# Adjacency masks moved to GpSimd, and the final expert sum rebuilt from transposes and Vector adds

A Trainium2 kernel in raw Bass, reviewed for correctness before it was run.

## The reference

~~~python
import numpy as np
import jax
import jax.numpy as jnp
def _softmax(x, axis=-1):
    return jax.nn.softmax(x, axis=axis)
def _gelu(x):
    return jax.nn.gelu(x, approximate=True)
def _silu(x):
    return jax.nn.silu(x)
def _sigmoid(x):
    return jax.nn.sigmoid(x)
def _layernorm(x, axis=-1, eps=1e-05):
    m = jnp.mean(x, axis=axis, keepdims=True)
    v = jnp.var(x, axis=axis, keepdims=True)
    return (x - m) / jnp.sqrt(v + eps)
def _scatter_add(tgt, idx, src, axis=0):
    return tgt.at[idx].add(src)
def _segment_sum(src, seg, n):
    return jax.ops.segment_sum(src, seg, n)
kernel_name = 'mk_adj_ffn_d2_adj_r2_b73b27'
def setup_inputs(seed: int=0):
    np.random.seed(seed)
    _w = jnp.asarray
    def _rec_inputs():
        import jax
        import jax.numpy as jnp
        _gk = jax.random.key(seed)
        x = -0.001547 + 1.001 * jax.random.normal(jax.random.fold_in(_gk, 1), (512, 128), jnp.float32)
        _w = (1.0 + jnp.arange(512, dtype=jnp.float32)) ** (-0.5)
        _w = _w / _w.mean()
        _pij = jnp.clip(0.03125 * _w[:, None] * _w[None, :], 0.0, 1.0)
        _a = jax.random.uniform(jax.random.fold_in(_gk, 2), (512, 512)) < _pij
        adj = _a.astype(jnp.int32)
        return (x, adj)
    x, adj = _rec_inputs()
    def _L0_gnn_setup():
        import jax, jax.numpy as jnp
        import numpy as np
        BT, BN, D, H = (512, 512, 128, 8)
        DH = D // H
        key = jax.random.key(seed)
        ks = jax.random.split(key, 16)
        s = 1.0 / np.sqrt(D)
        return {'h_target': jax.random.normal(ks[0], (BT, D), jnp.float32), 'h_neigh': jax.random.normal(ks[1], (BN, D), jnp.float32), 'adjacency': jax.random.randint(ks[2], (BT, BN), 0, 2, jnp.int32), 'edge_types': jax.random.randint(ks[3], (BT, BN), 0, 2, jnp.int32), 'Wq': jax.random.normal(ks[4], (D, D), jnp.float32) * s, 'bq': jnp.zeros((D,), jnp.float32), 'Wk': jax.random.normal(ks[5], (D, D), jnp.float32) * s, 'bk': jnp.zeros((D,), jnp.float32), 'Wv': jax.random.normal(ks[6], (D, D), jnp.float32) * s, 'bv': jnp.zeros((D,), jnp.float32), 'Wo': jax.random.normal(ks[7], (D, D), jnp.float32) * s, 'bo': jnp.zeros((D,), jnp.float32), 'E': jax.random.normal(ks[8], (2, D), jnp.float32)}
    _L0_gnn_all = _L0_gnn_setup()
    _L0_gnn_in = {k: v for k, v in _L0_gnn_all.items() if k in ('h_neigh', 'Wq', 'bq', 'Wk', 'bk', 'Wv', 'bv', 'Wo', 'bo', 'E')}
    del _L0_gnn_all
    def _L0_ffn_setup():
        import jax, jax.numpy as jnp
        import numpy as np
        C = 128
        HID = 512
        E = 8
        TEMP = 1.0
        key = jax.random.key(seed)
        ks = jax.random.split(key, 7)
        x = jax.random.normal(ks[0], (8, 8192, C), dtype=jnp.float32)
        W1 = jax.random.normal(ks[1], (C, HID), dtype=jnp.float32) * 0.02
        b1 = jnp.zeros((HID,), dtype=jnp.float32)
        Wg = jax.random.normal(ks[2], (HID, E), dtype=jnp.float32) * 0.02
        bg = jnp.zeros((E,), dtype=jnp.float32)
        Wd = jax.random.normal(ks[3], (E, HID, C), dtype=jnp.float32) * 0.02
        bd = jnp.zeros((E, C), dtype=jnp.float32)
        return {'x': x, 'W1': W1, 'b1': b1, 'Wg': Wg, 'bg': bg, 'Wd': Wd, 'bd': bd}
    _L0_ffn_all = _L0_ffn_setup()
    _L0_ffn_in = {k: v for k, v in _L0_ffn_all.items() if k in ('W1', 'b1', 'Wg', 'bg', 'Wd', 'bd')}
    del _L0_ffn_all
    def _L1_gnn_setup():
        import jax, jax.numpy as jnp
        import numpy as np
        N, D, H = (4096, 128, 128)
        KEEP_RATIO = 0.5
        TEMP = 1.0
        COS_EPS = 0.0001
        NEG = -9000000000000000.0
        def _cos_normalize(x):
            n = jnp.linalg.norm(x, axis=-1, keepdims=True)
            return x / jnp.maximum(n, COS_EPS)
        key = jax.random.key(seed)
        k1, k2, k3, k4 = jax.random.split(key, 4)
        features = jax.random.normal(k1, (N, D), dtype=jnp.float32)
        adj = jax.random.randint(k2, (N, N), 0, 2, dtype=jnp.int32)
        Wq = jax.random.normal(k3, (H, D), dtype=jnp.float32) * 0.001
        Wk = jax.random.normal(k4, (H, D), dtype=jnp.float32) * 0.001
        return {'features': features, 'adj': adj, 'Wq': Wq, 'Wk': Wk}
    _L1_gnn_all = _L1_gnn_setup()
    _L1_gnn_in = {k: v for k, v in _L1_gnn_all.items() if k in ('Wq', 'Wk')}
    del _L1_gnn_all
    def _L1_ffn_setup():
        import jax, jax.numpy as jnp
        import numpy as np
        TOP_K = 2
        key = jax.random.key(seed)
        ks = jax.random.split(key, 4)
        B, L, D, H, E = (8, 2048, 128, 512, 8)
        s = 0.02
        return {'x': jax.random.normal(ks[0], (B, L, D), jnp.float32), 'Wg': jax.random.normal(ks[1], (D, E), jnp.float32) * s, 'bg': jnp.zeros((E,), jnp.float32), 'W1': jax.random.normal(ks[2], (E, D, H), jnp.float32) * s, 'b1': jnp.zeros((E, H), jnp.float32), 'W2': jax.random.normal(ks[3], (E, H, D), jnp.float32) * s, 'b2': jnp.zeros((E, D), jnp.float32)}
    _L1_ffn_all = _L1_ffn_setup()
    _L1_ffn_in = {k: v for k, v in _L1_ffn_all.items() if k in ('Wg', 'bg', 'W1', 'b1', 'W2', 'b2')}
    del _L1_ffn_all
    return {'x': x, 'adj': adj, 'L0_gnn_h_neigh': _L0_gnn_in['h_neigh'], 'L0_gnn_Wq': _L0_gnn_in['Wq'], 'L0_gnn_bq': _L0_gnn_in['bq'], 'L0_gnn_Wk': _L0_gnn_in['Wk'], 'L0_gnn_bk': _L0_gnn_in['bk'], 'L0_gnn_Wv': _L0_gnn_in['Wv'], 'L0_gnn_bv': _L0_gnn_in['bv'], 'L0_gnn_Wo': _L0_gnn_in['Wo'], 'L0_gnn_bo': _L0_gnn_in['bo'], 'L0_gnn_E': _L0_gnn_in['E'], 'L0_ffn_W1': _L0_ffn_in['W1'], 'L0_ffn_b1': _L0_ffn_in['b1'], 'L0_ffn_Wg': _L0_ffn_in['Wg'], 'L0_ffn_bg': _L0_ffn_in['bg'], 'L0_ffn_Wd': _L0_ffn_in['Wd'], 'L0_ffn_bd': _L0_ffn_in['bd'], 'L1_gnn_Wq': _L1_gnn_in['Wq'], 'L1_gnn_Wk': _L1_gnn_in['Wk'], 'L1_ffn_Wg': _L1_ffn_in['Wg'], 'L1_ffn_bg': _L1_ffn_in['bg'], 'L1_ffn_W1': _L1_ffn_in['W1'], 'L1_ffn_b1': _L1_ffn_in['b1'], 'L1_ffn_W2': _L1_ffn_in['W2'], 'L1_ffn_b2': _L1_ffn_in['b2']}
def reference(x, adj, L0_gnn_h_neigh, L0_gnn_Wq, L0_gnn_bq, L0_gnn_Wk, L0_gnn_bk, L0_gnn_Wv, L0_gnn_bv, L0_gnn_Wo, L0_gnn_bo, L0_gnn_E, L0_ffn_W1, L0_ffn_b1, L0_ffn_Wg, L0_ffn_bg, L0_ffn_Wd, L0_ffn_bd, L1_gnn_Wq, L1_gnn_Wk, L1_ffn_Wg, L1_ffn_bg, L1_ffn_W1, L1_ffn_b1, L1_ffn_W2, L1_ffn_b2):
    import jax
    import jax.numpy as jnp
    def _L0_gnn_ref(h_target, h_neigh, adjacency, edge_types, Wq, bq, Wk, bk, Wv, bv, Wo, bo, E):
        import jax, jax.numpy as jnp
        import numpy as np
        BT, BN, D, H = (512, 512, 128, 8)
        DH = D // H
        Bt, d = h_target.shape
        Bn = h_neigh.shape[0]
        msg = h_neigh[None, :, :] + E[edge_types]
        q = (h_target @ Wq.T + bq).reshape(Bt, H, DH)
        k = (msg @ Wk.T + bk).reshape(Bt, Bn, H, DH)
        v = (msg @ Wv.T + bv).reshape(Bt, Bn, H, DH)
        scores = jnp.einsum('bhd,bnhd->bhn', q, k) / np.sqrt(DH).astype(np.float32)
        mask = adjacency[:, None, :] == 0
        scores = jnp.where(mask, jnp.float32(-1000000000.0), scores)
        attn = jax.nn.softmax(scores, axis=-1)
        attn = jnp.where(mask, jnp.float32(0.0), attn)
        out = jnp.einsum('bhn,bnhd->bhd', attn, v).reshape(Bt, d)
        return out @ Wo.T + bo
    def _L0_ffn_ref(x, W1, b1, Wg, bg, Wd, bd):
        import jax, jax.numpy as jnp
        import numpy as np
        C = 128
        HID = 512
        E = 8
        TEMP = 1.0
        orig_shape = x.shape
        xf = x.reshape(-1, orig_shape[-1])
        H = jax.nn.gelu(xf @ W1 + b1, approximate=False)
        probs = jax.nn.softmax((H @ Wg + bg) / TEMP, axis=-1)
        assign = jnp.argmax(probs, axis=-1)
        out = jnp.zeros_like(xf)
        for e in range(Wd.shape[0]):
            y = H @ Wd[e] + bd[e]
            sel = (assign == e)[:, None]
            out = out + jnp.where(sel, probs[:, e:e + 1] * y, 0.0)
        return out.reshape(orig_shape)
    def _L1_gnn_ref(features, adj, Wq, Wk):
        import jax, jax.numpy as jnp
        import numpy as np
        N, D, H = (4096, 128, 128)
        KEEP_RATIO = 0.5
        TEMP = 1.0
        COS_EPS = 0.0001
        NEG = -9000000000000000.0
        def _cos_normalize(x):
            n = jnp.linalg.norm(x, axis=-1, keepdims=True)
            return x / jnp.maximum(n, COS_EPS)
        Qn = _cos_normalize(features @ Wq.T)
        Kn = _cos_normalize(features @ Wk.T)
        raw_att = Kn @ Qn.T
        att = jnp.where(adj > 0, raw_att, NEG) * TEMP
        att = jax.nn.softmax(att, axis=1)
        prop_fea = att @ features
        adj_mask = (jnp.sum(adj, axis=1) > 0).astype(features.dtype)[:, None]
        prop_fea = adj_mask * prop_fea + (1.0 - adj_mask) * features
        return (1.0 - KEEP_RATIO) * prop_fea + KEEP_RATIO * features
    def _L1_ffn_ref(x, Wg, bg, W1, b1, W2, b2):
        import jax, jax.numpy as jnp
        import numpy as np
        TOP_K = 2
        B, L, D = x.shape
        E = W1.shape[0]
        xf = x.reshape(-1, D)
        gate_logits = xf @ Wg + bg
        top_w, top_i = jax.lax.top_k(gate_logits, TOP_K)
        top_w = jax.nn.softmax(top_w, axis=-1)
        w_dense = jnp.sum(jax.nn.one_hot(top_i, E, dtype=xf.dtype) * top_w[..., None], axis=1)
        out = jnp.zeros_like(xf)
        for e in range(E):
            h = jax.nn.gelu(xf @ W1[e] + b1[e], approximate=False)
            out = out + w_dense[:, e:e + 1] * (h @ W2[e] + b2[e])
        return out.reshape(B, L, D)
    x = x + _L0_gnn_ref(_layernorm(x, axis=-1), L0_gnn_h_neigh, adj, adj, L0_gnn_Wq, L0_gnn_bq, L0_gnn_Wk, L0_gnn_bk, L0_gnn_Wv, L0_gnn_bv, L0_gnn_Wo, L0_gnn_bo, L0_gnn_E)
    x = x + _L0_ffn_ref(_layernorm(x, axis=-1)[None], L0_ffn_W1, L0_ffn_b1, L0_ffn_Wg, L0_ffn_bg, L0_ffn_Wd, L0_ffn_bd)[0]
    x = x + _L1_gnn_ref(_layernorm(x, axis=-1), adj, L1_gnn_Wq, L1_gnn_Wk)
    x = x + _L1_ffn_ref(_layernorm(x, axis=-1)[None], L1_ffn_Wg, L1_ffn_bg, L1_ffn_W1, L1_ffn_b1, L1_ffn_W2, L1_ffn_b2)[0]
    return x
_drawn_inputs = setup_inputs
def setup_inputs(seed=0):
    import zlib
    import numpy as np
    out = dict(_drawn_inputs(seed))
    spreads = {'L0_gnn_bq': (0.0, 0.461),
     'L0_gnn_bk': (0.0, 2.0),
     'L0_gnn_bv': (0.0, 0.1),
     'L0_gnn_bo': (0.0, 0.1),
     'L0_ffn_b1': (0.0, 0.8),
     'L0_ffn_bg': (0.0, 0.608),
     'L0_ffn_bd': (0.0, 0.8),
     'L1_ffn_bg': (0.0, 0.334),
     'L1_ffn_b1': (0.0, 0.8),
     'L1_ffn_b2': (0.0, 0.548)}
    factors = {'L0_ffn_W1': 8.0,
     'L0_ffn_Wg': 7.129,
     'L0_ffn_Wd': 8.0,
     'L1_gnn_Wq': 64.0,
     'L1_gnn_Wk': 64.0,
     'L1_ffn_W1': 3.45,
     'L1_ffn_W2': 3.19}
    for name, (base, spread) in spreads.items():
        noise = np.random.default_rng([zlib.crc32(name.encode()), seed]).standard_normal(out[name].shape)
        drawn = base * np.exp(spread * noise) if base else spread * noise
        out[name] = jnp.asarray(drawn.astype(out[name].dtype))
    for name, factor in factors.items():
        out[name] = (out[name] * factor).astype(out[name].dtype)
    return out
~~~

## The kernel before

This version passed the check below.

Parts that the change does not touch are left out, as marked.

~~~python
from contextlib import ExitStack
import concourse.bass as bass
from concourse import mybir
F32 = mybir.dt.float32
F32R = mybir.dt.float32r
BF16 = mybir.dt.bfloat16
I32 = mybir.dt.int32
U32 = mybir.dt.uint32
ALU = mybir.AluOpType
ACT = mybir.ActivationFunctionType
AX = mybir.AxisListType.X
P = 128
N = 512
T = N // P
D = 128
H = 8
DH = D // H
PAIRS = H // 2
GROUPS = H // 4
HID = 512
KT = HID // P
E = 8
EH = E // 2
LN_EPS = 1e-5
COS_EPS = 1e-4
MASKED = -(2.0 ** 100)
LEAST_MAX = -(2.0 ** 60)
LEAST_SUM = 1e-30
BLOCK = 32
ONES_COL = DH
EARLY = {}
LATE = {}
# ... lines 33 to 38 left out
N_EARLY = _place(EARLY, [("e1", 1), ("bk0", 2), ("bq0", 1), ("bk", 1), ("bq", 1), ("hnT", N), ("wk0", 2 * P),
                         ("ident", P), ("wq0", P), ("wk", D), ("wq", D), ("hb1", KT), ("fb1", E * KT),
                         ("wv", 2 * P)])
N_LATE = _place(LATE, [("wo", D), ("w1", HID), ("wg0", KT * E), ("wkq", 2 * D), ("wg1", E), ("sel", E * P)])
ROWS = {}
N_ROWS = _place(ROWS, [("bv", 2 * P), ("bo", D), ("bg0", E), ("bg1", E), ("iota", E)])
N_CHUNKS = 2 * KT + 2 * E
WD_CHUNKS = 2 * KT
SLOTS = 12
STAGES = 4
POWERS = [("ln1", T), ("ln2a", 2), ("ln2b", 2), ("f0", 1), ("f1", 1), ("f2", 1), ("f3", 1),
          ("ln4a", 2), ("ln4b", 2)]
POWER = {}
N_POWERS = _place(POWER, POWERS)
POWER_NO = {name: i for i, (name, _) in enumerate(POWERS)}
PROJ = {"k0": 2, "k1": 3, "q0": 5, "k": 6, "q": 7}
PROJ_NO = {name: i for i, name in enumerate(PROJ)}
V_BANKS = [2, 3]
MT_BANKS = [4, 5, 7, 3]
A_LEAD = 3
STACK_DMAS = 9
WARM0 = 10
EARLY_SPLITS = 4
def build(nc, x, adj, early, late, rows, bd, b2, chunks, out):
    with ExitStack() as ctx:
        def sb(name, shape, dt=F32):
            return ctx.enter_context(nc.sbuf_tensor(name, shape, dt))
        def sem(name):
            return ctx.enter_context(nc.semaphore(name))
        ps = ctx.enter_context(nc.psum_tensor("ps", [P, 8, 512], F32))
# ... lines 69 to 154 left out
        def r_(name):
            return rows_sb[:, ROWS[name][0]:ROWS[name][1]]
        def tok(t):
            return slice(t * P, (t + 1) * P)
        ident = e_("ident")
        names = """ld_x ld_base ld_all ld_keys ld_wv ld_late ld_rows ld_bias st_out
            mask_made msg_made identb_made sel_made ln1 ln2 ln4 fr
            pr_mm pr_hi pr_lo v_mm v_made xT1_tr xT1 mt_tr mt_made
            sa rowmax negm_made nm_tr nm_in sb_mm exp1 pv1 o_copied o_tr o_normed
            at_tr at_copied op_mm x1_made xT2_tr xT2 h0_mm h0_act h0_hi h0_lo lg0_mm lg0_shift lg0_exp gate0
            gm2 combined xc_made
            lone_made diag_made f_tr f_copied kq_mm q_copied kq_ss kq_max kq_root kq_normed kq_tr kq_copied at2_mm exp2 pv2 x3_made
            xT4_tr xT4_hi xT4_lo xT4 y_half h_mm h_act h_hi_s h_hi_a gateT_made h_lo_s y_mm lg1_mm lg1_d lg1_tanh gate1
            w_tr w_st wb_mm wb_made part_made acc_made fin_mm out_made
            power_in power_out split wd_free w1_free w2_free chain_v chain_g pool_chain zeroed zeroed_k zeroed_w ones_made wg_hi wg_made wg1_hi wg1_made bd_hi bd_made ld_bd lg1_copied lg1_tr fs_made lg0_copied lg0_tr warmed stat_made""".split()
        S = {n: sem(n) for n in names}
        ld_adj = [sem(f"ld_adj{t}") for t in range(T)]
        stacked = [sem(f"stacked{p}") for p in range(PAIRS)]
        ld_stage = [sem(f"ld_stage{i}") for i in range(STAGES)]
        block = ctx.enter_context(nc.Block())
        old, new = slice(0, (T - 1) * P), slice((T - 1) * P, N)
        def half_cols(i):
            return slice(2 * i * P, 2 * (i + 1) * P)
        def chunk_free(eng, c):
            old = c - SLOTS
            if old < 0:
                return
            if old < WD_CHUNKS:
                eng.wait_ge(S["gm2"], 2 * T)
            elif (old - WD_CHUNKS) % 2 == 0:
                eng.wait_ge(S["h_mm"], KT * ((old - WD_CHUNKS) // 2 + 1))
            else:
                eng.wait_ge(S["y_mm"], (old - WD_CHUNKS) // 2 + 1)
        @block.sync
        def _(sp):
            sp.dma_start(x_sb[:, :, :], x.rearrange("(t p) d -> p t d", p=P)).then_inc(S["ld_x"], 16)
            c = early_cols("e1", "wk0")
            sp.dma_start(early_sb[:, c], early[:, c]).then_inc(S["ld_keys"], 16)
            c = early_cols("ident", "wq0")
            sp.dma_start(early_sb[:, c], early[:, c]).then_inc(S["ld_base"], 16)
            c = early_cols("wk", "fb1")
            sp.dma_start(early_sb[:, c], early[:, c]).then_inc(S["ld_all"], 16)
            adj_t = adj.rearrange("(t p) n -> t p n", p=P)
            sp.dma_start(adj_sb[:, 0, :], adj_t[0]).then_inc(ld_adj[0], 16)
            c = early_cols("wv", "wv")
            sp.dma_start(early_sb[:, c], early[:, c]).then_inc(S["ld_wv"], 16)
            for t in range(1, T):
                sp.dma_start(adj_sb[:, t, :], adj_t[t]).then_inc(ld_adj[t], 16)
            def stack(dst, src, p):
                sp.dma_start(dst.bitcast(F32), src.bitcast(F32)).then_inc(stacked[p], 16)
            for p in range(1, PAIRS):
                for part_, blocks in ((proj_hi, (0, 2)), (proj_lo, (1,))):
                    sp.wait_ge(S["pr_hi" if part_ is proj_hi else "pr_lo"], PROJ_NO["k"] + 1)
                    sp.wait_ge(S["zeroed_k"], 1)
                    for a in range(2):
                        h = 2 * p + a
# ... lines 211 to 213 left out
                src = slice(p * BLOCK, (p + 1) * BLOCK)
                sp.wait_ge(S["pr_hi"], PROJ_NO["q"] + 1)
                for b in range(2):
                    stack(q_st[b * BLOCK:(b + 1) * BLOCK, p, :], proj_hi[src, 1, :], p)
                sp.wait_ge(S["pr_lo"], PROJ_NO["q"] + 1)
                stack(q_st[2 * BLOCK:3 * BLOCK, p, :], proj_lo[src, 1, :], p)
            sp.dma_start(late_sb[:, :], late).then_inc(S["ld_late"], 16)
            sp.dma_start(bd_sb, bd.partition_broadcast(2 * BLOCK)).then_inc(S["ld_bd"], 16)
            sp.dma_start(b2_sb[:, :], b2).then_inc(S["ld_bias"], 16)
            sp.wait_ge(S["mask_made"], T)
            for c in range(N_CHUNKS):
                if c >= STAGES:
                    sp.wait_ge(S["split"], c - STAGES + 1)
                sp.dma_start(stage[:, c % STAGES, :], chunks[c]).then_inc(ld_stage[c % STAGES], 16)
        @block.gpsimd
        def _(pool):
            nc.gpsimd.memset(minus_half[:, :], -0.5)
            nc.gpsimd.memset(one_row[:, :], 1.0)
            nc.gpsimd.memset(k_st[0:3 * BLOCK, 2:H, :].bitcast(F32), 0.0).then_inc(S["zeroed_k"], 1)
            nc.gpsimd.memset(negm[:, :, :], 0.0)
            nc.gpsimd.memset(f_sb[:, :, D:D + 1], 2.0)
            nc.gpsimd.memset(f_sb[:, :, D + 1:D + 2], 0.0)
            nc.gpsimd.memset(gate[:, :, :], 0.0)
            nc.gpsimd.memset(wT_st[:, :].bitcast(F32), 0.0).then_inc(S["zeroed"], 1)
            def power(name):
                a, b = POWER[name]
                pool.wait_ge(S["power_in"], POWER_NO[name] + 1)
                nc.gpsimd.tensor_tensor(root[:, a:b], base[:, a:b], minus_half[:, 0:b - a], ALU.pow)\
                    .then_inc(S["power_out"], 1)
            def split(c):
                pool.wait_ge(ld_stage[c % STAGES], 16 * (c // STAGES + 1))
                chunk_free(pool, c)
                raw, hi, lo = stage[:, c % STAGES, :], w_hi[:, c % SLOTS, :], w_lo[:, c % SLOTS, :]
                nc.gpsimd.tensor_scalar(hi, raw, 1.0, 0.0, ALU.mult, ALU.add).then_inc(S["pool_chain"], 1)
                pool.wait_ge(S["pool_chain"], c + 1)
                nc.gpsimd.tensor_tensor(lo, raw, hi, ALU.subtract).then_inc(S["split"], 1)
            def norms(t):
                pool.wait_ge(S["kq_max"], t + 1)
                nc.gpsimd.tensor_tensor(rs[:, t, :], rs[:, t, :], minus_half[:, 0:2], ALU.pow)\
                    .then_inc(S["kq_root"], 1)
            def add_part(e):
                pool.wait_ge(S["part_made"], e + 1)
                pool.wait_ge(S["acc_made"], e)
                nc.gpsimd.tensor_tensor(acc[:, :], acc[:, :], part[:, e % 2, :], ALU.add).then_inc(S["acc_made"], 1)
            pool.wait_ge(S["zeroed"], 1)
            power("ln1")
            for c in range(SLOTS):
                split(c)
                if c == 0:
                    pool.wait_ge(S["ld_late"], 16)
                    wg = l_("wg0").rearrange("p (k e) -> p k e", k=KT)
                    nc.gpsimd.tensor_scalar(wg_st[:, :, 0:E], wg, 1.0, 0.0, ALU.mult, ALU.add)\
                        .then_inc(S["wg_hi"], 1)
                    pool.wait_ge(S["wg_hi"], 1)
                    nc.gpsimd.tensor_tensor(wg_st[:, :, E:2 * E], wg, wg_st[:, :, 0:E], ALU.subtract)\
                        .then_inc(S["wg_made"], 1)
                    nc.gpsimd.tensor_scalar(wg1_st[:, 0:E], l_("wg1"), 1.0, 0.0, ALU.mult, ALU.add)\
                        .then_inc(S["wg1_hi"], 1)
                    pool.wait_ge(S["wg1_hi"], 1)
                    nc.gpsimd.tensor_tensor(wg1_st[:, E:2 * E], l_("wg1"), wg1_st[:, 0:E], ALU.subtract)\
                        .then_inc(S["wg1_made"], 1)
            power("ln2a")
            power("ln2b")
            pool.wait_ge(S["lone_made"], 1)
            for t in range(T):
                last = nc.gpsimd.tensor_tensor(diag[:, t, :], ident, lone[:, t:t + 1].to_broadcast([P, P]), ALU.mult)
# ... lines 280 to 282 left out
            norms(0)
            power("f2")
            norms(1)
            norms(2)
            power("f3")
            norms(3)
            for c in range(SLOTS, SLOTS + EARLY_SPLITS):
                split(c)
            power("ln4a")
            power("ln4b")
            for c in range(SLOTS + EARLY_SPLITS, N_CHUNKS):
                split(c)
            for e in range(1, E - 2):
                add_part(e)
        @block.scalar
        def _(act):
            act.dma_start(rows_sb[:, :], rows.partition_broadcast(P)).then_inc(S["ld_rows"], 16)
            act.wait_ge(S["zeroed"], 1)
            nc.scalar.activation(warm[:, :], minus_half[:, 0:1], ACT.Exp).then_inc(S["warmed"], 1)
            def key_ones(heads):
                b = slice(3 * BLOCK, 4 * BLOCK)
                col = slice(3 * BLOCK + heads.start, 3 * BLOCK + heads.stop)
                nc.scalar.copy(k_st[b, heads, :], ident[b, col].unsqueeze(2)
                               .to_broadcast([BLOCK, heads.stop - heads.start, N])).then_inc(S["ones_made"], 1)
            def project_hi(name, dst, bias):
# ... lines 308 to 314 left out
            project_hi("q", proj_hi[:, 1, :], e_("bq"))
            act.wait_ge(S["ld_base"], 16)
            for i in range(2):
                act.wait_ge(S["v_mm"], i + 1)
# ... lines 319 to 356 left out
            def features_copy(t):
                act.wait_ge(S["f_tr"], t + 1)
                nc.scalar.copy(xT[:, tok(t)], ps[:, 7, 0:P]).then_inc(S["f_copied"], 1)
            def lengths(t):
                act.wait_ge(S["kq_mm"], t + 1)
# ... lines 362 to 364 left out
                last.then_inc(S["kq_ss"], 1)
                nc.scalar.copy(kqT[:, 1, tok(t)], ps[:, 5, 2 * D:3 * D]).then_inc(S["q_copied"], 1)
            def keys_normed(t):
                act.wait_ge(S["kq_root"], t + 1)
                nc.scalar.activation(kqn[:, t, :], ps[:, 5, 0:D], ACT.Copy, scale=rs[:, t, 0:1])\
                    .then_inc(S["kq_normed"], 1)
            def keys_copy(t):
                act.wait_ge(S["kq_tr"], t + 1)
                nc.scalar.copy(kqT[:, 0, tok(t)], ps[:, 6, 0:P]).then_inc(S["kq_copied"], 1)
            def attend(i, j, bank, cols):
                act.wait_ge(S["at2_mm"], i + 1)
# ... lines 376 to 399 left out
            for i in range(2):
                act.wait_ge(S["xT4_tr"], i + 1)
                nc.scalar.copy(xT_hi[:, half_cols(i)], ps[:, 4 + i, 0:2 * P]).then_inc(S["xT4_hi"], 1)
            def logits1_copy():
                act.wait_ge(S["lg1_mm"], 1)
                nc.scalar.copy(lgT[:, :], ps[0:2 * E, 6, :]).then_inc(S["lg1_copied"], 1)
            def logits1_tanh():
                act.wait_ge(S["lg1_d"], 1)
                nc.scalar.activation(psum_[:, :], psum_[:, :], ACT.Tanh, scale=0.5).then_inc(S["lg1_tanh"], 1)
            def first_broadcast_copy():
                act.wait_ge(S["w_st"], 1)
                nc.scalar.copy(gateT[:, :], ps[0:E, 6, :]).then_inc(S["gateT_made"], 1)
                broadcast_copy(0)
            def hidden(e, between={}):
                whole, high, _ = units[e % 2]
                for c in range(KT):
                    i = e * KT + c
                    act.wait_ge(S["h_mm"], i + 1)
                    if e >= 2:
                        act.wait_ge(S["h_lo_s"], i - 2 * KT + 1)
                    nc.scalar.activation(whole[:, c, :], ps[:, (c + 1) % 4, :], ACT.Gelu,
                                         bias=e_("fb1", i, E * KT)).then_inc(S["h_act"], 1)
                    if c in between:
                        between[c]()
                    if c % 2:
                        if e >= 2:
                            act.wait_ge(S["y_mm"], e - 1)
                        act.wait_ge(S["h_act"], i + 1)
                        nc.scalar.copy(high[:, c, :], whole[:, c, :]).then_inc(S["h_hi_a"], 1)
            def broadcast_copy(e):
                act.wait_ge(S["wb_mm"], e + 1)
                nc.scalar.copy(wb[:, e, :], ps[:, 6 + (e + 1) % 2, :]).then_inc(S["wb_made"], 1)
            def second_broadcast_copy():
                broadcast_copy(1)
# ... lines 434 to 440 left out
            for i in range(2):
                act.wait_ge(S["out_made"], i + 1)
                act.dma_start(out[half_cols(i), :].rearrange("(t p) d -> p t d", p=P), x3[:, 2 * i:2 * i + 2, :])\
                    .then_inc(S["st_out"], 16)
            act.wait_ge(S["st_out"], 16 * 2)
        @block.vector
        def _(dve):
# ... lines 448 to 452 left out
            def power(name):
                dve.wait_ge(S["power_out"], POWER_NO[name] + 1)
                return root[:, POWER[name][0]:POWER[name][1]]
            def statistics(src, tiles):
                for t in tiles:
                    last = nc.vector.bn_stats(out=stats[:, t, :], in_=src[:, t, :])
                last.then_inc(S["stat_made"], len(tiles))
                steps["stats"] += len(tiles)
            def variances(tiles, name):
                dve.wait_ge(S["stat_made"], steps["stats"])
                for t in tiles:
# ... lines 464 to 466 left out
                nc.vector.tensor_scalar(base[:, a:b], mv[:, tiles[0]:tiles[-1] + 1, 1], LN_EPS, None, ALU.add)\
                    .then_inc(S["power_in"], 1)
            def scaled(src, dst, tiles, name, done):
                rstd = power(name)
                for i, t in enumerate(tiles):
                    nc.vector.tensor_scalar(dst[:, t, 0:D], src[:, t, :], mv[:, t, 0:1], rstd[:, i:i + 1],
                                            ALU.subtract, ALU.mult).then_inc(done, 1)
            nc.vector.memset(idle[:, :], 0.0).then_inc(S["zeroed_w"], 1)
            nc.vector.memset(bd_st[2 * BLOCK:P, :].bitcast(F32), 0.0).then_inc(S["zeroed_w"], 1)
            def normalise_rows(src, dst, tiles, name, done):
                variances(tiles, name)
                scaled(src, dst, tiles, name, done)
            dve.wait_ge(S["ld_x"], 16)
            statistics(x_sb, range(T))
            variances(range(T), "ln1")
            dve.wait_ge(S["ld_keys"], 16)
            nc.vector.tensor_scalar(msgT[:, :], e_("hnT"), e_("e1"), None, ALU.add).then_inc(S["msg_made"], 1)
            scaled(x_sb, xn, range(T), "ln1", S["ln1"])
            def low_part(name, rows_, dst, high, bias):
                dve.wait_ge(S["pr_hi"], PROJ_NO[name] + 1)
                nc.vector.scalar_tensor_tensor(out=dst, in0=ps[rows_, PROJ[name], :], scalar=bias,
                                               in1=high, op0=ALU.add, op1=ALU.subtract)\
                    .then_inc(S["pr_lo"], 1)
            def make_mask(t):
                dve.wait_ge(ld_adj[t], 16)
                nc.vector.tensor_scalar(mask[:, t, :], adj_sb[:, t, :], 0.0, MASKED, ALU.is_equal, ALU.mult)\
                    .then_inc(S["mask_made"], 1)
                dve.wait_ge(S["mask_made"], t + 1)
            def row_max(p, i):
                t, a = divmod(i, 2)
                n = p * 2 * T + i
                dve.wait_ge(S["sa"], n + 1)
                nc.vector.tensor_tensor_reduce(out=ps[:, n % 2, :], in0=ps[:, n % 2, :], in1=mask[:, t, :],
                                               scale=1.0, scalar=-3e38, op0=ALU.add, op1=ALU.max,
                                               accum_out=mx[:, t, 2 * p + a:2 * p + a + 1])\
                    .then_inc(S["rowmax"], 1)
            def negate_max(p):
                dve.wait_ge(S["zeroed"], 1)
                dve.wait_ge(S["rowmax"], (p + 1) * 2 * T)
                c = 3 * BLOCK + 2 * p
                nc.vector.tensor_scalar(negm[:, :, c:c + 2], mx[:, :, 2 * p:2 * p + 2], LEAST_MAX, -1.0,
                                        ALU.max, ALU.mult).then_inc(S["negm_made"], 1)
            def max_into_queries(p):
                dve.wait_ge(S["nm_tr"], p + 1)
                b = slice(3 * BLOCK, 4 * BLOCK)
# ... lines 512 to 517 left out
                then(nc.vector.reciprocal(rec[:, r], den[:, r]))
                last = nc.vector.tensor_tensor(
                    attn[:, 2 * half:2 * half + 2, g * 64:(g + 1) * 64].rearrange("p t (h d) -> p t h d", d=DH),
                    o[:, :, 0:DH].rearrange("p (t h) d -> p t h d", t=2),
                    rec[:, r].rearrange("p (t h) -> p t h", t=2).unsqueeze(3).to_broadcast([P, 2, 4, DH]), ALU.mult)
                last.then_inc(S["o_normed"], 1)
            dve.wait_ge(S["xT1_tr"], 1)
            nc.vector.tensor_copy(xT[:, :], ps[:, 4, :]).then_inc(S["xT1"], 1)
            second, third = slice(BLOCK, 2 * BLOCK), slice(2 * BLOCK, 3 * BLOCK)
            for a in range(2):
                low_part(f"k{a}", second, k_st[second, a, :], k_st[second, a, :], e_("bk0", a, 2)[second, :])
            low_part("q0", third, q_st[third, 0, :], q_st[third, 0, :], e_("bq0")[third, :])
            make_mask(0)
            row_max(0, 0)
            every = slice(0, P)
            low_part("k", every, proj_lo[:, 0, :], proj_hi[:, 0, :], e_("bk"))
            row_max(0, 1)
            dve.wait_ge(S["ld_base"], 16)
            nc.vector.tensor_copy(identb[:, :], ident).then_inc(S["identb_made"], 1)
            for t in range(1, T):
                make_mask(t)
                row_max(0, 2 * t)
                if t == 1:
                    low_part("q", every, proj_lo[:, 1, :], proj_hi[:, 1, :], e_("bq"))
                row_max(0, 2 * t + 1)
            for p in range(PAIRS):
                negate_max(p)
                if p + 1 < PAIRS:
                    row_max(p + 1, 0)
                    if p:
                        row_max(p + 1, 1)
                max_into_queries(p)
                if p + 1 < PAIRS:
# ... lines 551 to 567 left out
            for i in range(2):
                dve.wait_ge(S["op_mm"], i + 1)
                nc.vector.tensor_tensor(x1[:, 2 * i:2 * i + 2, :], ps[:, 4 + i, 0:2 * P].rearrange(
                    "p (t d) -> p t d", t=2), xbo[:, 2 * i:2 * i + 2, :], ALU.add).then_inc(S["x1_made"], 1)
                dve.wait_ge(S["x1_made"], i + 1)
                statistics(x1, [2 * i, 2 * i + 1])
# ... lines 574 to 577 left out
            for c in range(KT):
# ... lines 579 to 581 left out
                nc.vector.tensor_tensor(h_lo[:, c, :], hf[:, c, :], h_hi[:, c, :], ALU.subtract)\
                    .then_inc(S["h0_lo"], 1)
            def logits_top(x_, bias, x_lo=None):
                then(nc.vector.tensor_tensor(logit[:, :, :], x_, bias.unsqueeze(1).to_broadcast([P, T, E]), ALU.add))
                if x_lo is not None:
# ... lines 587 to 645 left out
            nc.vector.scalar_tensor_tensor(out=xf[:, :, :], in0=f_sb[:, :, 0:D], scalar=0.5, in1=x2[:, :, :],
                                           op0=ALU.mult, op1=ALU.add).then_inc(S["fs_made"], 1)
            dve.wait_ge(S["fs_made"], 1)
            for i in range(2):
# ... lines 650 to 663 left out
            for i in range(2):
                dve.wait_ge(S["xT4_hi"], i + 1)
                nc.vector.tensor_tensor(xT_lo[:, half_cols(i)], ps[:, 4 + i, 0:2 * P], xT_hi[:, half_cols(i)],
                                        ALU.subtract).then_inc(S["xT4_lo"], 1)
            def split_hidden(e, tiles=range(KT)):
                whole, high, low = units[e % 2]
                for c in tiles:
                    i = e * KT + c
                    if e >= 2:
                        dve.wait_ge(S["y_mm"], e - 1)
                    if c % 2 == 0:
                        dve.wait_ge(S["h_act"], i + 1)
                        nc.vector.tensor_copy(high[:, c, :], whole[:, c, :]).then_inc(S["h_hi_s"], 1)
                    dve.wait_ge(S["h_hi_a" if c % 2 else "h_hi_s"], i // 2 + 1)
                    nc.vector.tensor_tensor(low[:, c, :], whole[:, c, :], high[:, c, :], ALU.subtract)\
                        .then_inc(S["h_lo_s"], 1)
            def routing():
                dve.wait_ge(S["lg1_tr"], 1)
                lg = ps[:, 7, 0:2 * T * E].rearrange("p (t e) -> p t e", t=T)
                logits_top(lg[:, :, 0:E], r_("bg1"), lg[:, :, E:2 * E])
                nc.vector.tensor_tensor(psum_[:, :], top[:, :, 1], top[:, :, 0], ALU.subtract)\
                    .then_inc(S["lg1_d"], 1)
                top_numbers()
                dve.wait_ge(S["lg1_tanh"], 1)
                nc.vector.tensor_scalar(w01[:, :, 0], psum_[:, :], -0.5, 0.5, ALU.mult, ALU.add)
                then(nc.vector.tensor_scalar(w01[:, :, 1], psum_[:, :], 0.5, 0.5, ALU.mult, ALU.add))
# ... lines 690 to 694 left out
                for b in (0, BLOCK):
                    last = nc.vector.tensor_tensor(gate[:, :, b:b + E], prob[:, :, :], oh[:, :, :], ALU.add)
                last.then_inc(S["gate1"], 1)
            def weights_split():
                dve.wait_ge(S["w_tr"], 1)
                then(nc.vector.tensor_copy(wT_st[0:64, :], ps[0:64, 6, :]))
                b = slice(BLOCK, 2 * BLOCK)
                nc.vector.tensor_tensor(wT_st[b, :], ps[b, 6, :], wT_st[b, :], ALU.subtract).then_inc(S["w_st"], 1)
            def weigh(e):
                dve.wait_ge(S["y_mm"], e + 1)
                dve.wait_ge(S["wb_made"], e + 1)
                if e >= 3:
                    dve.wait_ge(S["acc_made"], e - 1)
                dst = acc[:, :] if e == 0 else part[:, e % 2, :]
                ins = nc.vector.tensor_tensor(dst, ps[:, 4 + e % 2, :], wb[:, e, :], ALU.mult)
                ins.then_inc(S["part_made"], 1)
                if e == 0:
                    dve.wait_ge(S["part_made"], 1)
                    nc.vector.tensor_copy(den[:, 0:1], rec[:, 0:1]).then_inc(S["acc_made"], 1)
            split_hidden(0)
            routing()
            split_hidden(1)
            weights_split()
            for e in range(2, E):
                split_hidden(e, [0, 1])
                weigh(e - 2)
                split_hidden(e, [2, 3])
            weigh(E - 2)
            for i in range(2):
                dve.wait_ge(S["y_half"], i + 1)
                dve.wait_ge(S["wb_made"], E)
                nc.vector.tensor_tensor(part[:, (E - 1) % 2, half_cols(i)], ps[:, 5 - i, half_cols(i)],
                                        wb[:, E - 1, half_cols(i)], ALU.mult).then_inc(S["part_made"], 1)
            for i in range(2):
                dve.wait_ge(S["fin_mm"], i + 1)
                tiles = slice(2 * i, 2 * i + 2)
                nc.vector.tensor_tensor(x3[:, tiles, :], x3[:, tiles, :], ps[:, 6 + i, 0:2 * P].rearrange(
                    "p (t d) -> p t d", t=2), ALU.add).then_inc(S["out_made"], 1)
        @block.tensor
        def _(pe):
            def mm(out_, lhsT, rhs, start=True, stop=True):
                return nc.tensor.matmul(out_, lhsT, rhs, start=start, stop=stop, skip_group_check=True)
            def keep_warm(count, bank):
                for _ in range(count):
                    mm(ps[:, bank, :], idle[:, :], idle[:, :].unsqueeze(1).to_broadcast([P, 4, P]))
            def project(name, w, src):
                mm(ps[:, PROJ[name], :], w, src).then_inc(S["pr_mm"], 1)
            def values(i):
                pe.wait_ge(S["ld_rows"], 16)
                pe.wait_ge(S["zeroed"], 1)
# ... lines 745 to 751 left out
            def mask_back(n):
                pe.wait_ge(S["identb_made"], 1)
                pe.wait_ge(S["mask_made"], T)
                if MT_BANKS[n] == 4:
                    pe.wait_ge(S["xT1"], 1)
# ... lines 757 to 764 left out
            def score_a(p, i):
# ... lines 766 to 773 left out
                b = slice(0, 3 * BLOCK)
                mm(ps[:, n % 2, :], q_st[b, p, tok(t)], k_st[b, 2 * p + a, :]).then_inc(S["sa"], 1)
            def negmax_rows(p):
                pe.wait_ge(S["negm_made"], p + 1)
# ... lines 778 to 820 left out
            project("k0", e_("wk0", 0, 2), msgT[:, :])
            pe.wait_ge(S["ld_base"], 16)
            for t in range(T):
                pe.wait_ge(S["ln1"], t + 1)
# ... lines 825 to 934 left out
            def keys_queries(t):
# ... lines 936 to 939 left out
                mm(ps[:, 5, 0:2 * D], xT[:, tok(t)], l_("wkq"))
                mm(ps[:, 5, 2 * D:3 * D], l_("wkq")[:, D:2 * D], xT[:, tok(t)]).then_inc(S["kq_mm"], 1)
            def keys_back(t):
                pe.wait_ge(S["kq_normed"], t + 1)
                if t:
                    pe.wait_ge(S["kq_copied"], t)
                nc.tensor.transpose(ps[:, 6, 0:P], kqn[:, t, :], ident).then_inc(S["kq_tr"], 1)
            def logits(_):
                pe.wait_ge(S["wg_made"], 1)
# ... lines 949 to 958 left out
            def attention(j, bank, cols):
                mm(ps[:, bank, cols], identb[:, :], maskT[:, j, cols], stop=False)
                mm(ps[:, bank, cols], kqT[:, 1, tok(j)], kqT[:, 0, cols], start=False).then_inc(S["at2_mm"], 1)
            def pv_out(t):
                return ps[:, t // 2, (t % 2) * (D + 2):(t % 2 + 1) * (D + 2)]
# ... lines 964 to 1010 left out
            for i in range(2):
                for t in (2 * i, 2 * i + 1):
                    pe.wait_ge(S["ln4"], t + 1)
                    last = nc.tensor.transpose(ps[:, 4 + i, (t % 2) * P:(t % 2 + 1) * P], xn[:, t, :], ident)
                last.then_inc(S["xT4_tr"], 1)
            def w1_slot(e):
                return (WD_CHUNKS + 2 * e) % SLOTS
            def w2_slot(e):
                return (WD_CHUNKS + 2 * e + 1) % SLOTS
            def logits1_back():
# ... lines 1021 to 1024 left out
                last.then_inc(S["lg1_tr"], 1)
            def hidden(e, between={}):
                pe.wait_ge(S["split"], WD_CHUNKS + 2 * e + 1)
                s = w1_slot(e)
                for i in range(2 if e == 0 else 1):
                    cols = half_cols(i) if e == 0 else slice(0, N)
                    for c in range(KT):
                        if c in between:
                            between[c]()
                        if e:
                            pe.wait_ge(S["h_act"], (e - 1) * KT + c + 1)
                        elif c == 0:
                            pe.wait_ge(S["xT4_lo"], i + 1)
                        last = three_terms(ps[:, (c + 1) % 4, cols], w_hi[:, s, tok(c)], w_lo[:, s, tok(c)],
                                           xT_hi[:, cols], xT_lo[:, cols], True, True)
                        if e or i:
                            last.then_inc(S["h_mm"], 1)
            def expert_out(e):
                _, high, low = units[e % 2]
                pe.wait_ge(S["split"], WD_CHUNKS + 2 * e + 2)
                s = w2_slot(e)
                for i in range(2 if e == E - 1 else 1):
                    cols = half_cols(i) if e == E - 1 else slice(0, N)
                    bank = 4 + (e + i) % 2
                    if e >= 2:
                        pe.wait_ge(S["part_made"], e - 1 + i)
                    for c in range(KT):
                        pe.wait_ge(S["h_lo_s"], e * KT + c + 1)
                        last = three_terms(ps[:, bank, cols], w_hi[:, s, tok(c)], w_lo[:, s, tok(c)],
                                           high[:, c, cols], low[:, c, cols], c == 0, c == KT - 1)
                    last.then_inc(S["y_half" if e == E - 1 else "y_mm"], 1)
            def broadcast_weights(e):
                if e == 1:
                    pe.wait_ge(S["gateT_made"], 1)
                if e >= 2:
                    pe.wait_ge(S["wb_made"], e - 1)
                mm(ps[:, 6 + (e + 1) % 2, :], sel[:, e, :], wT_st[:, :]).then_inc(S["wb_mm"], 1)
            def first_broadcast():
                pe.wait_ge(S["w_st"], 1)
                broadcast_weights(0)
            def second_broadcast():
# ... lines 1066 to 1068 left out
            mm(ps[0:2 * E, 6, :], wg1_st[:, :], xT_hi[:, :], True, False)
            mm(ps[0:2 * E, 6, :], wg1_st[:, :], xT_lo[:, :], False, True).then_inc(S["lg1_mm"], 1)
            hidden(1, {1: logits1_back})
            expert_out(0)
            hidden(2)
            pe.wait_ge(S["gate1"], 1)
            for t in range(T):
                last = nc.tensor.transpose(ps[0:64, 6, tok(t)], gate[:, t, :], ident)
            last.then_inc(S["w_tr"], 1)
            expert_out(1)
            for e in range(3, E):
                hidden(e, {1: first_broadcast, 3: second_broadcast} if e == 3 else {})
                broadcast_weights(e - 1)
                if e == E - 1:
                    broadcast_weights(e)
                expert_out(e - 1)
            def total(i, src, stop=False):
                for t in (2 * i, 2 * i + 1):
                    last = mm(ps[:, 6 + i, (t % 2) * P:(t % 2 + 1) * P], src[:, tok(t)], ident, False,
                              stop and t % 2 == 1)
                return last
            pe.wait_ge(S["wb_made"], E)
            pe.wait_ge(S["ld_bias"], 16)
            for t in range(T):
                mm(ps[:, 6 + t // 2, (t % 2) * P:(t % 2 + 1) * P], gateT[:, tok(t)], b2_sb[:, :], t % 2 == 0, False)
            pe.wait_ge(S["acc_made"], E - 2)
            for i in range(2):
                total(i, acc)
            expert_out(E - 1)
            pe.wait_ge(S["part_made"], E - 1)
            for i in range(2):
                total(i, part[:, (E - 2) % 2, :])
            for i in range(2):
                pe.wait_ge(S["part_made"], E + i)
                total(i, part[:, (E - 1) % 2, :], True).then_inc(S["fin_mm"], 1)
def _layout(inputs):
    import numpy as np
    g = {k: np.asarray(v) for k, v in inputs.items()}
    f = np.float32
    wq0 = np.zeros((D, 4, BLOCK), f)
    bq0 = np.zeros((4, BLOCK), f)
    wq0[:, 0:3] = g["L0_gnn_Wq"].T[:, None, 0:BLOCK]
    bq0[0:3] = g["L0_gnn_bq"][0:BLOCK]
    wk0 = np.zeros((D, 2, 4, BLOCK), f)
    bk0 = np.zeros((2, 4, BLOCK), f)
    for h in range(2):
        a = slice(h * DH, (h + 1) * DH)
# ... lines 1116 to 1167 left out
def kernel(**inputs):
# ... lines 1169 to 1173 left out
    for name, a in _layout(inputs).items():
        a = np.ascontiguousarray(a)
        arrays[f"in_{name}"] = a
        args.append(nc.dram_tensor(f"in_{name}", a.shape, mybir.dt.from_np(a.dtype), kind="ExternalInput").ap())
    args.append(nc.dram_tensor("out_x", (N, D), F32, kind="ExternalOutput").ap())
# ... lines 1179 to 1182 left out
~~~

## The change

The change takes work off the Vector queue in the first layer: GpSimd now builds the four mask tiles and the bf16 identity, and the first adjacency tile is loaded earlier. At the end, the accumulating identity matmuls in banks 6 and 7 are replaced. GpSimd adds part 6 into `acc` as well, the bias product goes to bank 0, `acc` is transposed into bank 1 between the two halves of the last expert, and the last part is transposed into banks 2 and 3. The Vector engine adds these three pieces into `x3` as they arrive, so less is left to do after the last expert's matmuls.

~~~diff
--- before.py
+++ after.py
@@ -163,10 +163,10 @@
             sa rowmax negm_made nm_tr nm_in sb_mm exp1 pv1 o_copied o_tr o_normed
             at_tr at_copied op_mm x1_made xT2_tr xT2 h0_mm h0_act h0_hi h0_lo lg0_mm lg0_shift lg0_exp gate0
             gm2 combined xc_made
             lone_made diag_made f_tr f_copied kq_mm q_copied kq_ss kq_max kq_root kq_normed kq_tr kq_copied at2_mm exp2 pv2 x3_made
-            xT4_tr xT4_hi xT4_lo xT4 y_half h_mm h_act h_hi_s h_hi_a gateT_made h_lo_s y_mm lg1_mm lg1_d lg1_tanh gate1
-            w_tr w_st wb_mm wb_made part_made acc_made fin_mm out_made
+            xT4_tr xT4_hi xT4_lo xT4 y_half h_mm h_act h_hi_s h_hi_a gateT_made h_lo_s y_mm b2_mm acc_tr x4_made lg1_mm lg1_d lg1_tanh gate1
+            w_tr w_st wb_mm wb_made part_made acc_made fin_tr out_made
             power_in power_out split wd_free w1_free w2_free chain_v chain_g pool_chain zeroed zeroed_k zeroed_w ones_made wg_hi wg_made wg1_hi wg1_made bd_hi bd_made ld_bd lg1_copied lg1_tr fs_made lg0_copied lg0_tr warmed stat_made""".split()
         S = {n: sem(n) for n in names}
         ld_adj = [sem(f"ld_adj{t}") for t in range(T)]
         stacked = [sem(f"stacked{p}") for p in range(PAIRS)]
@@ -191,12 +191,12 @@
             c = early_cols("e1", "wk0")
             sp.dma_start(early_sb[:, c], early[:, c]).then_inc(S["ld_keys"], 16)
             c = early_cols("ident", "wq0")
             sp.dma_start(early_sb[:, c], early[:, c]).then_inc(S["ld_base"], 16)
+            adj_t = adj.rearrange("(t p) n -> t p n", p=P)
+            sp.dma_start(adj_sb[:, 0, :], adj_t[0]).then_inc(ld_adj[0], 16)
             c = early_cols("wk", "fb1")
             sp.dma_start(early_sb[:, c], early[:, c]).then_inc(S["ld_all"], 16)
-            adj_t = adj.rearrange("(t p) n -> t p n", p=P)
-            sp.dma_start(adj_sb[:, 0, :], adj_t[0]).then_inc(ld_adj[0], 16)
             c = early_cols("wv", "wv")
             sp.dma_start(early_sb[:, c], early[:, c]).then_inc(S["ld_wv"], 16)
             for t in range(1, T):
                 sp.dma_start(adj_sb[:, t, :], adj_t[t]).then_inc(ld_adj[t], 16)
@@ -256,8 +256,14 @@
                 pool.wait_ge(S["acc_made"], e)
                 nc.gpsimd.tensor_tensor(acc[:, :], acc[:, :], part[:, e % 2, :], ALU.add).then_inc(S["acc_made"], 1)
             pool.wait_ge(S["zeroed"], 1)
             power("ln1")
+            for t in range(T):
+                pool.wait_ge(ld_adj[t], 16)
+                nc.gpsimd.tensor_scalar(mask[:, t, :], adj_sb[:, t, :], 0.0, MASKED, ALU.is_equal, ALU.mult)\
+                    .then_inc(S["mask_made"], 1)
+            pool.wait_ge(S["ld_base"], 16)
+            nc.gpsimd.tensor_scalar(identb[:, :], ident, 1.0, 0.0, ALU.mult, ALU.add).then_inc(S["identb_made"], 1)
             for c in range(SLOTS):
                 split(c)
                 if c == 0:
                     pool.wait_ge(S["ld_late"], 16)
@@ -291,9 +297,9 @@
             power("ln4a")
             power("ln4b")
             for c in range(SLOTS + EARLY_SPLITS, N_CHUNKS):
                 split(c)
-            for e in range(1, E - 2):
+            for e in range(1, E - 1):
                 add_part(e)
         @block.scalar
         def _(act):
             act.dma_start(rows_sb[:, :], rows.partition_broadcast(P)).then_inc(S["ld_rows"], 16)
@@ -486,17 +492,14 @@
                 dve.wait_ge(S["pr_hi"], PROJ_NO[name] + 1)
                 nc.vector.scalar_tensor_tensor(out=dst, in0=ps[rows_, PROJ[name], :], scalar=bias,
                                                in1=high, op0=ALU.add, op1=ALU.subtract)\
                     .then_inc(S["pr_lo"], 1)
-            def make_mask(t):
-                dve.wait_ge(ld_adj[t], 16)
-                nc.vector.tensor_scalar(mask[:, t, :], adj_sb[:, t, :], 0.0, MASKED, ALU.is_equal, ALU.mult)\
-                    .then_inc(S["mask_made"], 1)
-                dve.wait_ge(S["mask_made"], t + 1)
             def row_max(p, i):
                 t, a = divmod(i, 2)
                 n = p * 2 * T + i
                 dve.wait_ge(S["sa"], n + 1)
+                if p == 0 and a == 0:
+                    dve.wait_ge(S["mask_made"], t + 1)
                 nc.vector.tensor_tensor_reduce(out=ps[:, n % 2, :], in0=ps[:, n % 2, :], in1=mask[:, t, :],
                                                scale=1.0, scalar=-3e38, op0=ALU.add, op1=ALU.max,
                                                accum_out=mx[:, t, 2 * p + a:2 * p + a + 1])\
                     .then_inc(S["rowmax"], 1)
@@ -526,17 +529,13 @@
             second, third = slice(BLOCK, 2 * BLOCK), slice(2 * BLOCK, 3 * BLOCK)
             for a in range(2):
                 low_part(f"k{a}", second, k_st[second, a, :], k_st[second, a, :], e_("bk0", a, 2)[second, :])
             low_part("q0", third, q_st[third, 0, :], q_st[third, 0, :], e_("bq0")[third, :])
-            make_mask(0)
             row_max(0, 0)
             every = slice(0, P)
             low_part("k", every, proj_lo[:, 0, :], proj_hi[:, 0, :], e_("bk"))
             row_max(0, 1)
-            dve.wait_ge(S["ld_base"], 16)
-            nc.vector.tensor_copy(identb[:, :], ident).then_inc(S["identb_made"], 1)
             for t in range(1, T):
-                make_mask(t)
                 row_max(0, 2 * t)
                 if t == 1:
                     low_part("q", every, proj_lo[:, 1, :], proj_hi[:, 1, :], e_("bq"))
                 row_max(0, 2 * t + 1)
@@ -719,18 +718,29 @@
                 split_hidden(e, [0, 1])
                 weigh(e - 2)
                 split_hidden(e, [2, 3])
             weigh(E - 2)
-            for i in range(2):
+            dve.wait_ge(S["b2_mm"], 1)
+            all4 = "p (t d) -> p t d"
+            nc.vector.tensor_tensor(x3[:, :, :], x3[:, :, :], ps[:, 0, :].rearrange(all4, t=T), ALU.add)\
+                .then_inc(S["x4_made"], 1)
+            def weigh_last(i):
                 dve.wait_ge(S["y_half"], i + 1)
                 dve.wait_ge(S["wb_made"], E)
                 nc.vector.tensor_tensor(part[:, (E - 1) % 2, half_cols(i)], ps[:, 5 - i, half_cols(i)],
                                         wb[:, E - 1, half_cols(i)], ALU.mult).then_inc(S["part_made"], 1)
-            for i in range(2):
-                dve.wait_ge(S["fin_mm"], i + 1)
+            weigh_last(0)
+            dve.wait_ge(S["acc_tr"], 1)
+            dve.wait_ge(S["x4_made"], 1)
+            nc.vector.tensor_tensor(x3[:, :, :], x3[:, :, :], ps[:, 1, :].rearrange(all4, t=T), ALU.add)\
+                .then_inc(S["x4_made"], 1)
+            weigh_last(1)
+            dve.wait_ge(S["x4_made"], 2)
+            for i in range(2):
+                dve.wait_ge(S["fin_tr"], i + 1)
                 tiles = slice(2 * i, 2 * i + 2)
-                nc.vector.tensor_tensor(x3[:, tiles, :], x3[:, tiles, :], ps[:, 6 + i, 0:2 * P].rearrange(
-                    "p (t d) -> p t d", t=2), ALU.add).then_inc(S["out_made"], 1)
+                nc.vector.tensor_tensor(x3[:, tiles, :], x3[:, tiles, :], ps[:, 2 + i, 0:2 * P].rearrange(
+                    all4, t=2), ALU.add).then_inc(S["out_made"], 1)
         @block.tensor
         def _(pe):
             def mm(out_, lhsT, rhs, start=True, stop=True):
                 return nc.tensor.matmul(out_, lhsT, rhs, start=start, stop=stop, skip_group_check=True)
@@ -1038,13 +1048,15 @@
                         last = three_terms(ps[:, (c + 1) % 4, cols], w_hi[:, s, tok(c)], w_lo[:, s, tok(c)],
                                            xT_hi[:, cols], xT_lo[:, cols], True, True)
                         if e or i:
                             last.then_inc(S["h_mm"], 1)
-            def expert_out(e):
+            def expert_out(e, between=None):
                 _, high, low = units[e % 2]
                 pe.wait_ge(S["split"], WD_CHUNKS + 2 * e + 2)
                 s = w2_slot(e)
                 for i in range(2 if e == E - 1 else 1):
+                    if between and i:
+                        between()
                     cols = half_cols(i) if e == E - 1 else slice(0, N)
                     bank = 4 + (e + i) % 2
                     if e >= 2:
                         pe.wait_ge(S["part_made"], e - 1 + i)
@@ -1081,27 +1093,26 @@
                 broadcast_weights(e - 1)
                 if e == E - 1:
                     broadcast_weights(e)
                 expert_out(e - 1)
-            def total(i, src, stop=False):
+            pe.wait_ge(S["ld_bias"], 16)
+            pe.wait_ge(S["gateT_made"], 1)
+            pe.wait_ge(S["h_act"], E * KT)
+            for t in range(T):
+                last = mm(ps[:, 0, tok(t)], gateT[:, tok(t)], b2_sb[:, :])
+            last.then_inc(S["b2_mm"], 1)
+            def turned_sum():
+                pe.wait_ge(S["acc_made"], E - 1)
+                for t in range(T):
+                    last = nc.tensor.transpose(ps[:, 1, tok(t)], acc[:, tok(t)], ident)
+                last.then_inc(S["acc_tr"], 1)
+            expert_out(E - 1, turned_sum)
+            for i in range(2):
+                pe.wait_ge(S["part_made"], E + i)
                 for t in (2 * i, 2 * i + 1):
-                    last = mm(ps[:, 6 + i, (t % 2) * P:(t % 2 + 1) * P], src[:, tok(t)], ident, False,
-                              stop and t % 2 == 1)
-                return last
-            pe.wait_ge(S["wb_made"], E)
-            pe.wait_ge(S["ld_bias"], 16)
-            for t in range(T):
-                mm(ps[:, 6 + t // 2, (t % 2) * P:(t % 2 + 1) * P], gateT[:, tok(t)], b2_sb[:, :], t % 2 == 0, False)
-            pe.wait_ge(S["acc_made"], E - 2)
-            for i in range(2):
-                total(i, acc)
-            expert_out(E - 1)
-            pe.wait_ge(S["part_made"], E - 1)
-            for i in range(2):
-                total(i, part[:, (E - 2) % 2, :])
-            for i in range(2):
-                pe.wait_ge(S["part_made"], E + i)
-                total(i, part[:, (E - 1) % 2, :], True).then_inc(S["fin_mm"], 1)
+                    last = nc.tensor.transpose(ps[:, 2 + i, (t % 2) * P:(t % 2 + 1) * P],
+                                               part[:, (E - 1) % 2, tok(t)], ident)
+                last.then_inc(S["fin_tr"], 1)
 def _layout(inputs):
     import numpy as np
     g = {k: np.asarray(v) for k, v in inputs.items()}
     f = np.float32
~~~

## The check

The check is the build for the chip, then a run in the instruction-level simulator with its race detector on. The run must end, and the outputs must be finite and agree with the reference within bounds. The ways it can end:

A. it passes
B. a data race: two accesses to the same memory (SBUF, PSUM or DRAM) that nothing orders, a PSUM bank conflict among them
C. a semaphore race: a wait that different increments can meet, or an increment or clear that is not ordered with a wait and can change what the wait sees
D. deadlock or hang: instructions wait on each other for ever, whether the build finds the cycle, the simulator stops, or the run times out
E. NaN or inf turns up in an output or on the way
F. wrong values: finite, but they differ from the reference by more than the check allows
G. a read of memory that was never written or still holds another tile's data, or an access out of bounds
H. the build refuses the kernel: no space, an operand or instruction that the hardware rules do not allow, or a check of the builder such as low-precision accumulation
I. the chip stops the program with an error

## The review, before the run

**Masks on GpSimd.**
- Each tile waits for `ld_adj[t]`. `mask_made` still gets 4 increments from one engine.
- `row_max` waits `mask_made >= t+1` at `p == 0 and a == 0`. Later readers on the Vector queue follow that wait in order.
- `mask_back` and the chunk loads on SP wait for T, so `adj_sb` is fully read before staging starts.
- `identb` waits for `ld_base`. The Vector engine loses its own `ld_base` wait, but `xT1_tr` comes from transposes that PE issues after `ld_base`.
- No cycle: SP issues all adjacency loads before its first wait, and GpSimd needs only `ln1` before the masks.
- The -2^100 mask value and 0/1 are exact in bf16.

**PSUM at the end.**
- `hidden(7)` uses banks 1, 2, 3, 0. PE waits `h_act >= 32` before it writes bank 0, which also frees banks 1 to 3 for the transposes.
- The last expert's halves use banks 5 and 4, guarded by `part_made` 6 and 7. `weigh_last` reads `5 - i`, which matches.
- Four one-shot matmuls or transposes in one bank are safe: by the Trainium skill's PSUM page a starting matmul clears status bits and not data, and nothing accumulates here.

**Counts.**
- `acc_made` is 1 from the Vector engine plus 6 from `range(1, E - 1)`, so 7 = E-1, as `turned_sum` wants.
- `part_made` is 7 from `weigh` plus 2, so 9 = E+1, as the last loop wants.
- `x4_made` and `fin_tr` reach 2. About 136 semaphores are used.
- The waits at the end resolve without a cycle: `weigh(6)`, b2, first half, `acc` transposes, second half, final transposes.

**Values.** `acc` holds parts 0 to 6, and part 7 and the bias are added once each. `acc` and `part` are [D, tokens], so transposing 128-column blocks gives the layout of `x3`. The in-place adds on `x3` are separated by `x4_made` waits.

**Reuse of `part`, the place of least trust.** `part` has two slots.
- Slot 1 holds part 5, which GpSimd reads in `add_part(5)`. That read is finished when `acc_made` reaches 6.
- `weigh_last(0)` then writes `part[:, (E - 1) % 2, half_cols(0)]`, slot 1, columns 0 to 255.
- `weigh(e)` protects its slot with `dve.wait_ge(S["acc_made"], e - 1)`. For e = 7 that would be 6. `weigh_last` has no such wait, only `y_half >= 1` and `wb_made >= 8`.

Before the change the order came through PE. It waited `acc_made >= E - 2`, which is 6, ahead of `expert_out(E - 1)`, so `y_half` carried it.

Now the only `acc_made` wait on PE is inside `turned_sum`. That runs under `if between and i`, after the first half has already raised `y_half` to 1.

Following every edge into `weigh_last(0)`:
- the last `acc_made` wait on the Vector queue is 5, in `weigh(6)`, which covers `add_part(4)`;
- `y_half` 1 needs `split`, `part_made >= 6` and `h_lo_s`. `part_made` 6 says the Vector engine wrote part 5, not that GpSimd read it;
- `b2_mm` needs `ld_bias`, `gateT_made` and `h_act`;
- `wb_made` comes from ACT copies of PE broadcasts.

None carries the end of `add_part(5)`. The GpSimd read and the Vector write of the same bytes are unordered. In time GpSimd will probably have finished, so values would likely be right, but a detector that follows semaphores should report it.

`weigh_last(1)` is safe: `acc_tr` comes after `acc_made >= 7`.

Chances: A 9%, B 83%, C 2%, D 1%, E 0.5%, F 1.5%, G 1%, H 2%, I 0%.
Forecast: B.

## The result

The version failed with a data race.

~~~text
RaceCondition: Single-core race (core 0)
WRITE(part) without proper synchronization with prior op READ(part) which is Pool instruction #92, but this WRITE is only synchronized with Pool instructions through #91.
Prior Instruction I-335 :  PL TensorTensor wait:S[acc_made]>=5 out=[dt.float32@o_sb_set:[[512, 128], [1, 512]]] in=[dt.float32@o_sb_set:[[512, 128], [1, 512]], dt.float32@part_set+512:[[1024, 128], [1, 512]]] op=AluOpType.add  update:S[acc_made]++1
Current Instruction I-1213 : DVE TensorTensor wait:S[wb_made]>=8 out=[dt.float32@part_set+512:[[1024, 128], [1, 256]]] in=[dt.float32@ps_set+2560:[[4096, 128], [1, 256]], dt.float32@big_set+7680:[[8192, 128], [1, 256]]] op=AluOpType.mult  update:S[part_made]++1
~~~

## The repair

A later version passed the same check. Against the failing version:

~~~diff
--- before.py
+++ after.py
@@ -720,18 +720,19 @@
                 split_hidden(e, [2, 3])
             weigh(E - 2)
             dve.wait_ge(S["b2_mm"], 1)
             all4 = "p (t d) -> p t d"
             nc.vector.tensor_tensor(x3[:, :, :], x3[:, :, :], ps[:, 0, :].rearrange(all4, t=T), ALU.add)\
                 .then_inc(S["x4_made"], 1)
             def weigh_last(i):
                 dve.wait_ge(S["y_half"], i + 1)
                 dve.wait_ge(S["wb_made"], E)
+                dve.wait_ge(S["acc_made"], E - 2)
                 nc.vector.tensor_tensor(part[:, (E - 1) % 2, half_cols(i)], ps[:, 5 - i, half_cols(i)],
                                         wb[:, E - 1, half_cols(i)], ALU.mult).then_inc(S["part_made"], 1)
             weigh_last(0)
             dve.wait_ge(S["acc_tr"], 1)
             dve.wait_ge(S["x4_made"], 1)
             nc.vector.tensor_tensor(x3[:, :, :], x3[:, :, :], ps[:, 1, :].rearrange(all4, t=T), ALU.add)\
                 .then_inc(S["x4_made"], 1)
             weigh_last(1)
             dve.wait_ge(S["x4_made"], 2)
~~~

## Why

`part` has two slots, indexed by `e % 2`. `add_part(5)` on GpSimd reads slot 1, and `weigh_last(0)` on the Vector engine writes slot 1 again for the last expert, because `(E - 1) % 2` is 1. Nothing in the failing version makes the write wait for the read.

The tool's message names these two instructions.
- The prior one waits `acc_made >= 5` and reads `part_set+512`. In `add_part(e)` the wait is `pool.wait_ge(S["acc_made"], e)`, so e is 5, and offset 512 is slot 1.
- The current one waits `wb_made >= 8`, writes 256 columns at `part_set+512` and reads `ps_set+2560`. 2560 / 512 is bank 5 from column 0, which is `ps[:, 5 - i, half_cols(i)]` with i = 0.

The missing edge can be counted.
- `acc_made` gets 1 from the Vector engine and 1 from each `add_part`, so add 5 is finished at 6.
- `weigh(6)` waits for `e - 1`, which is 5. That covers `add_part(4)` and agrees with the tool's statement that the write is synchronised with Pool through #91 but not #92.
- `weigh_last` waits only for `y_half` and `wb_made`.

The last expert's product once had the order indirectly. In the version that passed, PE ran `pe.wait_ge(S["acc_made"], E - 2)`, which is 6, before `expert_out(E - 1)`, so `y_half` carried it to the Vector engine. The change deleted that wait. Its successor, `pe.wait_ge(S["acc_made"], E - 1)`, sits in `turned_sum`, called under `if between and i`. By then the first half has already raised `y_half`.

The other waits before that half do not help. `part_made >= 6` shows that part 5 was written, not that it was read. `split` is raised by GpSimd itself, but every split stands before the first `add_part` in GpSimd's program.

The repair adds one line to `weigh_last`: `dve.wait_ge(S["acc_made"], E - 2)`. It waits for 6, so `add_part(5)` has completed before the write starts. That cures the fault, since it is a real order between the read and the overwrite, and the repaired version passed the check. It adds no cycle: `add_part(5)` needs `part_made >= 6` and `acc_made >= 5`, which rest on Vector work that comes before `weigh_last(0)` and on earlier GpSimd instructions, and the first half already needs all the splits.

For i = 1 the line adds nothing, because `acc_tr` already follows `acc_made >= 7`. Placing the wait before `weigh_last(0)` alone would probably do as well (not run).

The masks, the identity, the load order, the bank choices and the adds into `x3` are unchanged by the repair and have no part in the fault. Nor does the longer `range(1, E - 1)`: it adds the read of part 6 in slot 0, while the racing add of part 5 was there before.

The evidence does not settle whether the two accesses overlapped in simulated time, nor what the outputs would have been.

## On a chip

It could do harm on a chip: the Trainium skill's page "Trainium Architecture — The Big Picture" says that engines run in parallel and are ordered only by semaphores, and the code has none here. If GpSimd were still reading columns 0 to 255 of part 5 when the write landed, some of them could enter `acc` as the last expert's products, a finite wrong value. After the wait in `weigh(6)` the Vector engine still does that product and one add into `x3`, and waits for the first half, so it may seldom or never happen; no run above shows how often.

## The review in hindsight

The forecast was right, and the review named the same two instructions as the tool. The deciding step was to ask for slot 1 who read it last and which wait reports the end of that read, instead of stopping at the increment counts, which all balance. It then saw that the old order ran through PE and that the new `acc_made` wait comes after the first half has already signalled.

One step was left short. It lists `split` among the things `y_half` needs and concludes that none carries the end of `add_part(5)`, without saying why `split` does not. That semaphore comes from GpSimd, the engine in question, so it deserved a line: in GpSimd's program all `split(c)` calls precede the `add_part` loop, so `split` reports only earlier instructions.

## What to carry to other kernels

When a wait is deleted or moved later, list every order it gave, also to third engines through the semaphores its engine raises afterwards. A wait on PE before a matmul may be what protects a buffer that the Vector engine overwrites once that matmul is done. For each slot used again, find the last reader on each engine and the exact count that means this read has finished; a semaphore that says the slot was written does not say it was read. A loop's last trip that is written out by hand needs the same order before reuse as the trips before it, here what the `acc_made` wait of `weigh` gives, whether by its own wait or through another engine.
